# Transformer layers with causal attention and low-rank, looked-up and ternary weights

A Trainium2 kernel in raw Bass, and a series of changes to it. Each change is traced through the code, then its result is given.

The kernel runs a sequence of phases, each with its own semaphores and one instruction stream per engine. In `attention`, eight projection jobs write PSUM banks 2 and 3. Their results are split into three bfloat16 parts, stored to `parts_d`, and loaded back as stacked rows of `aug_q` and `aug_k`, four heads per group and four group slots. A first pass of 38 batches per group computes masked scores on TensorE, and VectorE takes row maxima from them. The negated maxima become extra rows of `aug_q`, so the second pass yields shifted scores in banks 2 to 5, which ScalarE exponentiates into `probs` and TensorE multiplies with the values. Counting semaphores such as `p1_ready`, `p1_max`, `exp_done`, `pv_done` and `loaded` order the engines and the DMAs.

## The inputs

The reference program's inputs, by name, type and shape:

~~~text
L0_attn_a_x: float32 [2, 1024, 256]
L0_attn_a_lora_start_indices: int32 [4]
L0_attn_a_Wq: float32 [256, 256]
L0_attn_a_Aq: float32 [4, 16, 256]
L0_attn_a_Bq: float32 [4, 256, 16]
L0_attn_a_Wk: float32 [256, 256]
L0_attn_a_Ak: float32 [4, 16, 256]
L0_attn_a_Bk: float32 [4, 256, 16]
L0_attn_a_Wv: float32 [256, 256]
L0_attn_a_Av: float32 [4, 16, 256]
L0_attn_a_Bv: float32 [4, 256, 16]
L0_attn_a_Wo: float32 [256, 256]
L0_attn_a_Ao: float32 [4, 16, 256]
L0_attn_a_Bo: float32 [4, 256, 16]
L0_attn_b_Wq: float32 [256, 256]
L0_attn_b_Wk: float32 [256, 256]
L0_attn_b_Wv: float32 [256, 256]
L0_attn_b_Wf: float32 [32, 256]
L0_attn_b_bf: float32 [32]
L0_attn_b_Wo: float32 [256, 256]
L0_ffn_lut: float32 [16]
L0_ffn_gate_idx: int32 [688, 256]
L0_ffn_up_idx: int32 [688, 256]
L0_ffn_down_idx: int32 [256, 688]
L1_attn_a_W_qkv: float32 [256, 768]
L1_attn_a_b_qkv: float32 [768]
L1_attn_a_W_out: float32 [256, 256]
L1_attn_a_b_out: float32 [256]
L1_attn_b_gamma: float32 [256]
L1_attn_b_beta: float32 [256]
L1_attn_b_W_in: float32 [256, 384]
L1_attn_b_b_in: float32 [384]
L1_attn_b_W_out: float32 [128, 256]
L1_attn_b_b_out: float32 [256]
L1_attn_b_W_skip: float32 [256, 256]
L1_attn_b_b_skip: float32 [256]
L1_ffn_W_fc: float32 [1024, 256]
L1_ffn_W_proj: float32 [256, 1024]
~~~

## The kernel

This version passes the check below. Parts that the changes do not touch are left out, as marked.

~~~python
from contextlib import ExitStack
import numpy as np
import concourse.bass as bass
from concourse import mybir
F32 = mybir.dt.float32
BF16 = mybir.dt.bfloat16
I32 = mybir.dt.int32
ACT = mybir.ActivationFunctionType
ALU = mybir.AluOpType
AX = mybir.AxisListType.X
P = 128
BATCH, SEQ, DIM = 2, 1024, 256
TILES = SEQ // P
KD = DIM // P
CHUNK = 512
CHUNKS = SEQ // CHUNK
EPS = 1e-5
N_LORA, RANK = 4, 16
LR = N_LORA * RANK
LUT = 16
INTER = 688
IT = -(-INTER // P)
HIDDEN = 1024
HT = HIDDEN // P
GROUP = 64
SCAN = 128
GH = 4
SLOTS = 4
PAIRS = [(0, 0), (0, 1), (0, 2), (1, 0), (1, 1), (2, 0)]
NP = len(PAIRS)
RUNS = [(0, 3), (3, 2), (5, 1)]
MROW = 96
NEG = -1e30
ONE_PAIR = float(np.array(0x3F803F80, np.uint32).view(np.float32))
class Phase:
    def __init__(self, nc, old):
        self.nc, self.old, self.ctx, self.mine = nc, old, ExitStack(), []
    def sem(self, name):
        s = self.ctx.enter_context(self.nc.semaphore(name))
        self.mine.append(s)
        return s
# ... lines 42 to 44 left out
    def block(self):
        b = self.ctx.enter_context(self.nc.Block())
        return b
# ... lines 48 to 54 left out
def build(nc, io, out, upto=99):
    old = []
    with ExitStack() as ctx:
        def sb(name, shape, dt=F32):
            return ctx.enter_context(nc.sbuf_tensor(name, shape, dt))
# ... lines 60 to 116 left out
        ps = ctx.enter_context(nc.psum_tensor("ps", [P, 8, CHUNK], F32))
        def psb(bank, rows, cols):
            return ps[0:rows, bank, :].bitcast(BF16)[:, 0:cols]
        parts_d = nc.dram_tensor("parts_scratch", [2, KD, 3, P, SEQ], BF16, kind="Internal").ap()
        cparts_d = nc.dram_tensor("gates_scratch", [3, 32, SEQ], BF16, kind="Internal").ap()
        def prologue():
            with Phase(nc, old) as ph:
# ... lines 124 to 128 left out
                NL = KD * 2 * INTER + IT * DIM
                HALF = (NL // 2) // 2 * 2
# ... lines 131 to 140 left out
                NG = 2048 // GROUP
# ... lines 142 to 180 left out
                def _(pool):
                    pool.memset(idx[:, KD * 2 * INTER + (IT - 1) * DIM:NL], 0).then_inc(idx_clear, 1)
                    pool.memset(onesf[:], 1.0)
                    pool.memset(row_no[:], 0.0)
                    for v in range(LUT):
                        pool.wait_ge(picked, 2 * v + 2)
                        if v:
                            pool.wait_ge(pooled, v)
                        if v == 0:
                            pool.tensor_scalar(wL[:, HALF:NL], pick2, 1.0, 0.0, ALU.mult, ALU.add).then_inc(pooled, 1)
                        else:
                            pool.tensor_tensor(wL[:, HALF:NL], wL[:, HALF:NL], pick2, ALU.add).then_inc(pooled, 1)
                    pool.wait_ge(pooled, LUT)
                @block.vector
                def _(dve):
# ... lines 196 to 236 left out
                def _(act):
                    act.wait_ge(ld_fc, 64)
                    act.activation(idb[:], idf[:], ACT.Copy).then_inc(id_ready, 1)
                    act.activation(masks[:], un[:, 0, :], ACT.Copy).then_inc(id_ready, 1)
                    for m in range(2):
                        act.activation(wb[:, m, :], wraw[:, m, :], ACT.Copy).then_inc(absd, 1)
                        act.wait_ge(absd, 2 * m + 1)
                        if m:
                            act.wait_ge(tern_done, 1)
                        act.activation(wabs, wb[:, m, :], ACT.Abs).then_inc(absd, 1)
                    for m in range(2):
                        for j in range(4):
                            q = 4 * m + j
                            act.wait_ge(tr_ready, q + 1)
                            src = psb(q % 2, P, 512).rearrange("p (a b) -> p a b", a=4)
                            if m == 0:
                                dst = w1T[:, :, 2 * j * P:(2 * j + 2) * P].rearrange("p k (i n) -> p k i n", i=2)
                                src = psb(q % 2, P, 512).rearrange("p (k i n) -> p k i n", k=KD, i=2)
                                for k in range(KD):
                                    a = act.activation(dst[:, k], src[:, k], ACT.Copy)
                            else:
                                dst = w2T[:, 2 * j:2 * j + 2, :]
                                a = act.activation(dst, psb(q % 2, P, 512).rearrange("p (i n) -> p i n", i=2), ACT.Copy)
                            a.then_inc(tr_free, 1)
                @block.tensor
                def _(pe):
                    pe.wait_ge(id_ready, 1)
                    for m in range(2):
                        pe.wait_ge(tern_done, m + 1)
                        for j in range(4):
                            q = 4 * m + j
                            if q >= 2:
                                pe.wait_ge(tr_free, q - 1)
                            for k in range(KD):
                                for i in range(2):
                                    if m == 0:
                                        src = wb[:, 0, (2 * j + i) * DIM + k * P:(2 * j + i) * DIM + (k + 1) * P]
                                        at = (k * 2 + i) * P
                                    else:
                                        src = wb[:, 1, k * HIDDEN + (2 * j + i) * P:k * HIDDEN + (2 * j + i + 1) * P]
                                        at = (i * 2 + k) * P
                                    t = pe.transpose(psb(q % 2, P, 1024)[:, at:at + P], src, idb[:])
                            t.then_inc(tr_ready, 1)
        def row_tiles(name, kind, w=None, bias=(), norms=1, store=False, row=None, fill_keys=None):
            with Phase(nc, old) as ph:
                sem = lambda s: ph.sem(f"{name}_{s}")
# ... lines 283 to 293 left out
                def _(sp):
                    ph.clear_old(sp)
                    if kind == "load":
                        xi = io["x"][bass.ds(row, 1), :, :].rearrange("o (t p) n -> p (o t) n", p=P)
                        for t in range(TILES):
                            sp.dma_start(x[:, t, :], xi[:, t, :]).then_inc(x_in[t], 16)
                        sp.dma_start(la, io["loraA"].rearrange("(a r) n -> r a n", r=LR)).then_inc(lora_ld, 16)
                        sp.dma_start(lb, io["loraB"].rearrange("(a r) n -> r a n", r=LR)).then_inc(lora_ld, 16)
                        sp.dma_start(wA[:].rearrange("p a k n -> p (a k) n"),
                                     io["wA"].rearrange("(m p) n -> p m n", p=P)).then_inc(base_ld, 16)
                    if store:
                        xo = out[bass.ds(row, 1), :, :].rearrange("o (t p) n -> p (o t) n", p=P)
                        for t in range(TILES):
                            if kind != "dump":
                                sp.wait_ge(x_new, t + 1)
                            sp.dma_start(xo[:, t, :], x[:, t, :]).then_inc(stored, 16)
                        sp.wait_ge(stored, 16 * TILES)
                if kind == "dump":
                    return
                @block.gpsimd
                def _(pool):
                    if fill_keys:
                        if fill_keys == "gates":
                            pool.memset(arena_k[0:MROW], 0.0).then_inc(filled, 1)
                            pool.wait_ge(filled, 1)
                        pool.memset(arena_k[MROW:MROW + 3], ONE_PAIR).then_inc(filled, 1)
                    for n in range(TILES * len(bias)):
                        t, i = n // len(bias), n % len(bias)
                        if i:
                            pool.wait_ge(biased, n)
                        pool.tensor_tensor(x[:, t, :], x[:, t, :], bias[i], ALU.add).then_inc(biased, 1)
                @block.tensor
                def _(pe):
# ... lines 327 to 332 left out
                    def project(t):
# ... lines 334 to 346 left out
                        for i, (lhsT, rhs) in enumerate(parts):
                            mm = pe.matmul(po, lhsT, rhs, start=(i == 0), stop=(i == len(parts) - 1))
                        mm.then_inc(po_ready, 1)
                    def turn(t):
                        pe.wait_ge(n_ready[norms - 1], t + 1)
# ... lines 352 to 368 left out
                    if kind == "load":
                        pe.wait_ge(lora_masked, 4)
                        for a in range(4):
                            if a:
                                pe.wait_ge(w_ready, a)
                            for k in range(KD):
                                mm = pe.matmul(ps[:, 6, k * DIM:(k + 1) * DIM], la[:, a, k * P:(k + 1) * P], lb[:, a, :],
                                               start=True, stop=True)
                            mm.then_inc(delta_ready, 1)
                @block.vector
                def _(dve):
                    n_chain = [0]
                    def settle(ins):
                        n_chain[0] += 1
                        ins.then_inc(chain, 1)
                        dve.wait_ge(chain, n_chain[0])
                    def residual(t):
                        if kind == "load":
# ... lines 387 to 389 left out
                        if bias:
                            dve.wait_ge(biased, len(bias) * (t + 1))
                        po = ps[:, t % 2, 0:DIM]
                        if kind == "tern":
# ... lines 394 to 438 left out
                def _(act):
                    def keep_in(t):
                        act.wait_ge(turned_in, t + 1)
                        if t >= 2:
                            act.wait_ge(po_ready, t - 1)
                        act.activation(attnT[:, t % 2].rearrange("p k n -> p (k n)"), ps[:, 2 + t % 2, 0:DIM],
                                       ACT.Copy).then_inc(attnT_ready, 1)
                    def root(t, j):
                        act.wait_ge(var_ready[j], t + 1)
                        act.activation(sd[:, j, t:t + 1], var[:, j, t:t + 1], ACT.Sqrt).then_inc(sd_ready[j], 1)
                    def keep_out(t):
                        act.wait_ge(pt_ready, t + 1)
                        tok = slice(t * P, (t + 1) * P)
                        a = act.activation(xnT[:, :, tok], ps[:, 4 + t % 2, 0:DIM].rearrange("p (k n) -> p k n", k=KD), ACT.Copy)
                        if norms == 2:
                            for k in range(KD):
                                a = act.activation(uT[:, k, tok], ps[:, 4 + t % 2, (2 + k) * P:(3 + k) * P], ACT.Identity,
                                                   scale=gb[:, 0, k:k + 1], bias=gb[:, 1, k:k + 1])
                        a.then_inc(pt_free, 1)
                    lag = 2 + norms
                    if kind == "attn":
                        keep_in(0)
                    for t in range(TILES + lag):
                        if kind == "attn" and t + 1 < TILES:
                            keep_in(t + 1)
                        if norms and t < TILES:
                            root(t, 0)
                        if norms == 2 and 1 <= t < TILES + 1:
                            root(t - 1, 1)
                        if norms and t >= lag:
                            keep_out(t - lag)
        def lut_hidden(name):
            with Phase(nc, old) as ph:
# ... lines 472 to 476 left out
                def _(sp):
                    ph.clear_old(sp)
                @block.tensor
                def _(pe):
                    for n, (i, c) in enumerate(jobs):
                        r, tok = min(P, INTER - i * P), slice(c * CHUNK, (c + 1) * CHUNK)
                        if n >= 4:
                            pe.wait_ge(h_ready, n - 3)
                        for g in range(2):
                            for k in range(KD):
                                mm = pe.matmul(ps[0:r, bank(n) + g, :], wgu[:, k, g * INTER + i * P:g * INTER + i * P + r],
                                               xnT[:, k, tok], start=(k == 0), stop=(k == KD - 1))
                        mm.then_inc(gu_ready, 1)
                @block.scalar
                def _(act):
                    for n, (i, c) in enumerate(jobs):
                        r = min(P, INTER - i * P)
                        act.wait_ge(gu_ready, n + 1)
                        if n >= 4:
                            act.wait_ge(h_ready, n - 3)
                        act.activation(probs[0:r, n % 4, 0, :], ps[0:r, bank(n), :], ACT.Silu).then_inc(silu_ready, 1)
                @block.vector
                def _(dve):
                    for n, (i, c) in enumerate(jobs):
                        r, tok = min(P, INTER - i * P), slice(c * CHUNK, (c + 1) * CHUNK)
                        dve.wait_ge(silu_ready, n + 1)
                        dve.tensor_tensor(hT[0:r, i, tok], ps[0:r, bank(n) + 1, :], probs[0:r, n % 4, 0, :],
                                          ALU.mult).then_inc(h_ready, 1)
        def tern_hidden(name):
            with Phase(nc, old) as ph:
# ... lines 507 to 511 left out
                def _(sp):
                    ph.clear_old(sp)
                @block.tensor
                def _(pe):
                    def sums(c):
                        pe.wait_ge(sq_ready, HT * (c + 1))
                        for t in range(c * TILES // CHUNKS, (c + 1) * TILES // CHUNKS):
                            for m in range(HT):
                                mm = pe.matmul(ps[:, 7, t:t + 1], hsq[:, m, t * P:(t + 1) * P], onesf[:, 0:1],
                                               start=(m == 0), stop=(m == HT - 1))
                        mm.then_inc(ms_ready, 1)
                    for n, (m, c) in enumerate(jobs):
                        if n >= 4:
                            pe.wait_ge(h_ready, n - 3)
                        for k in range(KD):
                            mm = pe.matmul(ps[:, n % 4, :], w1T[:, k, m * P:(m + 1) * P], xnT[:, k, c * CHUNK:(c + 1) * CHUNK],
                                           start=(k == 0), stop=(k == KD - 1))
                        mm.then_inc(f_ready, 1)
                    for c in range(CHUNKS):
                        sums(c)
# ... lines 532 to 537 left out
                def _(act):
                    for n, (m, c) in enumerate(jobs):
                        act.wait_ge(f_ready, n + 1)
                        if n >= 4:
                            act.wait_ge(h_ready, n - 3)
                        act.activation(probs[:, n % 4, 0, :], ps[:, n % 4, :], ACT.Relu).then_inc(relu_ready, 1)
                        if n:
                            square(act, n - 1)
                    square(act, len(jobs) - 1)
                    act.wait_ge(chain, 1)
                    act.activation(rms[:, 1, :], rms[:, 0, :], ACT.Sqrt).then_inc(root_ready, 1)
                @block.vector
                def _(dve):
                    for n, (m, c) in enumerate(jobs):
                        dve.wait_ge(relu_ready, n + 1)
                        dve.scalar_tensor_tensor(out=hT[:, m, c * CHUNK:(c + 1) * CHUNK], in0=ps[:, n % 4, :], scalar=0.0,
                                                 in1=probs[:, n % 4, 0, :], op0=ALU.max, op1=ALU.mult).then_inc(h_ready, 1)
                    dve.wait_ge(ms_ready, CHUNKS)
                    dve.tensor_scalar(rms[:, 0, :], ps[:, 7, 0:TILES], 1.0 / HIDDEN, float(np.finfo(np.float32).eps),
                                      ALU.mult, ALU.add).then_inc(chain, 1)
                    dve.wait_ge(root_ready, 1)
                    dve.reciprocal(rms[:, 2, :], rms[:, 1, :]).then_inc(chain, 1)
        def scan():
            with Phase(nc, old) as ph:
# ... lines 562 to 569 left out
                def _(sp):
                    ph.clear_old(sp)
                @block.tensor
                def _(pe):
                    for c in range(CHUNKS):
                        for e in order:
                            for k in range(KD):
                                mm = pe.matmul(ps[:, 3 * c + e, :], win[:, k, e * SCAN:(e + 1) * SCAN],
                                               uT[:, k, c * CHUNK:(c + 1) * CHUNK], start=(k == 0), stop=(k == KD - 1))
                            mm.then_inc(g_ready, 1)
                @block.scalar
                def _(act):
                    for c in range(CHUNKS):
                        tok = slice(c * CHUNK, (c + 1) * CHUNK)
                        act.wait_ge(g_ready, 3 * c + 1)
                        act.activation(alpha[:, tok], ps[:, 3 * c, :], ACT.Sigmoid, bias=bin_[:, 0:1]).then_inc(gate_done, 1)
                        act.wait_ge(g_ready, 3 * c + 3)
                        act.activation(tc[:, tok], ps[:, 3 * c + 2, :], ACT.Tanh, bias=bin_[:, 2:3]).then_inc(gate_done, 1)
                @block.vector
                def _(dve):
                    for c in range(CHUNKS):
                        tok = slice(c * CHUNK, (c + 1) * CHUNK)
                        dve.wait_ge(gate_done, 2 * c + 1)
                        dve.tensor_scalar(oma[:, tok], alpha[:, tok], -1.0, 1.0, ALU.mult, ALU.add).then_inc(one_minus, 1)
                        dve.wait_ge(g_ready, 3 * c + 2)
                        dve.scalar_tensor_tensor(out=ab[:, tok], in0=ps[:, 3 * c + 1, :], scalar=bin_[:, 1:2], in1=alpha[:, tok],
                                                 op0=ALU.add, op1=ALU.mult).then_inc(ab_ready, 1)
                        dve.wait_ge(one_minus, c + 1)
                        dve.wait_ge(ab_ready, c + 1)
                        dve.tensor_tensor_scan(hs[:, tok], oma[:, tok], ab[:, tok],
                                               hs[:, c * CHUNK - 1:c * CHUNK] if c else 0.0, ALU.mult, ALU.add).then_inc(h_ready, 1)
                        dve.wait_ge(gate_done, 2 * c + 2)
                        dve.wait_ge(h_ready, c + 1)
                        dve.tensor_tensor(yT[:, tok], hs[:, tok], tc[:, tok], ALU.mult).then_inc(y_ready, 1)
        PASS1 = []
        for half in range(2):
            for t in range(4 * half, TILES):
                n = min(P * (t + 1) - CHUNK * half, CHUNK)
                per = CHUNK // n if CHUNK // n != 3 else 2
                for h0 in range(0, GH, per):
                    PASS1.append((half, n, h0, per, t, t // 4 == half))
        PASS2 = [(c, j) for c in range(CHUNKS) for j in range(4 * (c + 1))]
        AHEAD = 0.2
        width = [(c + 1) * CHUNK - max(c * CHUNK, j * P) for c, j in PASS2]
        ends = [(sum(width[:k]) + width[k] * (i + 1) / 4) / sum(width) for k in range(len(PASS2)) for i in range(4)]
        DEAL = [[[] for _ in range(4)] for _ in PASS2]
        EARLY = 0
        for b in range(len(PASS1)):
            due = (b + 1) / len(PASS1) - AHEAD
            ahead = 1 if due > 0 else 2
            EARLY += ahead == 2
            at = min(i for i, e in enumerate(ends) if e > due + ahead - 1 - 1e-9)
            DEAL[at // 4][at % 4].append((ahead, b))
        LAST_MAX = max(k for k in range(len(PASS2)) for p in DEAL[k] if (1, len(PASS1) - 1) in p)
        TURN_MAX = LAST_MAX + 1
        JOBS = [(a, dt, c) for dt in range(KD) for c in range(CHUNKS) for a in range(2)]
        FIRST = len(JOBS) // KD
        done = lambda n: [("rot", n), ("rem1", n), ("rem2", n)]
        ORDER = [("qk", 0)]
        for n in range(1, 6):
            ORDER += [("qk", n)] + done(n - 1) + [("v", t) for t in (2 * n - 8, 2 * n - 7) if t >= 0]
        rest = [("qk", 6)] + done(5) + [("v", 4), ("qk", 7)] + done(6) + [("v", 5)] + done(7) + [("v", 6), ("v", 7)]
        for b in range(len(PASS1)):
            ORDER.append(("max", b))
            if b % 2 == 1 and rest:
                ORDER.append(rest.pop(0))
        ORDER += rest
        def attention(name, d, w, scale=1.0, q_scale=None, rope=False, bias=False, gates=False):
            heads = DIM // d
            groups = heads // GH
            in_tile = P // d
            M = d + 1
            rows1 = MROW
            rows2 = MROW + 3
            with Phase(nc, old) as ph:
                sem = lambda s: ph.sem(f"{name}_{s}")
                (p_ready, f_ready, r_ready, cos_ready, roped, src_ready, cast1, rem1, cast2, rem2, v_ready, v_kept,
                 z_ready, ones, gact, gdve, gstored) = (
                    sem(s) for s in ("p_ready", "f_ready", "r_ready", "cos_ready", "rope", "src_ready", "cast1", "rem1", "cast2",
                                     "rem2", "v_ready", "v_kept", "z_ready", "ones", "gact", "gdve", "gstored"))
                stored = [sem("stored_even"), sem("stored_odd")]
                loaded = [sem(f"loaded{s}") for s in range(SLOTS)]
                placed = [sem(f"placed{s}") for s in range(2)]
                filled, p1_ready, p1_max, mp_ready, turned, misc_free, mT_ready = (
                    sem(s) for s in ("filled", "p1_ready", "p1_max", "mp_ready", "turned", "misc_free", "mT_ready"))
                p2_ready, exp_done, pv_done, u_ready, normed, chain, clean = (
                    sem(s) for s in ("p2_ready", "exp_done", "pv_done", "u_ready", "normed", "chain", "clean"))
                block = ph.block()
                vh = v_aug[:, :, 0:heads * M].rearrange("p t (h e) -> p t h e", e=M)
                n_load = 2 * len(RUNS) + (1 if gates else 0)
                QK, ROT, V, ACC, MISC = 2, 4, 6, 6, 7
                two = lambda a: a.rearrange("p (b n) -> p b n", b=2)
                stage, stage_t = probs[:].rearrange("p a b n -> p (a b n)"), attn_tok[:].rearrange("p t n -> p (t n)")
                f, fcos, fsin, fsrc = (two(stage[:, i * 1024:(i + 1) * 1024]) for i in range(4))
                if not rope:
                    fsrc = f
                rem = u_sb
                pt = stage_t[:, 0:1536].bitcast(BF16).rearrange("p (b r n) -> p b r n", b=2, r=3)
                g_log, g_min, g_cum = (stage[0:32, i * SEQ:(i + 1) * SEQ] for i in (1, 2, 3))
# ... lines 669 to 672 left out
                def _(sp):
                    ph.clear_old(sp)
                    def store(n):
                        a, dt, c = JOBS[n]
                        sp.wait_ge(cast1, n + 1)
                        sp.wait_ge(cast2, n + 1)
                        sp.wait_ge(rem2, n + 1)
                        sp.dma_start(parts_d[a, dt, :, :, c * CHUNK:(c + 1) * CHUNK].rearrange("r p n -> p r n"),
                                     pt[:, n % 2]).then_inc(stored[n % 2], 16)
                    def load(g):
                        s, dt, h0 = g % SLOTS, g * GH // in_tile, g * GH % in_tile
                        if g >= SLOTS:
                            sp.wait_ge(p2_ready, 2 * len(PASS2) * (g - SLOTS + 1))
                        src = lambda side: parts_d[side, dt].rearrange("r (e h) t -> r e h t", h=in_tile)[:, :, h0:h0 + GH, :]
                        for part, (r, n) in enumerate(RUNS):
                            sp.dma_start(aug_q[r * d:(r + n) * d, s, :, :],
                                         src(0)[part].unsqueeze(0).to_broadcast([n, d, GH, SEQ])).then_inc(loaded[s], 16)
                            sp.dma_start(aug_k[r * d:(r + n) * d, s, :, :],
                                         src(1)[0:n].rearrange("r e h t -> (r e) h t")).then_inc(loaded[s], 16)
                        if gates:
                            if g == 0:
                                sp.wait_ge(gdve, 7)
                                sp.dma_start(cparts_d.rearrange("r p n -> p r n"), g_pt).then_inc(gstored, 16)
                                sp.wait_ge(gstored, 16)
                            sp.dma_start(aug_k[NP * d:NP * d + 3, s, :, :], cparts_d[:, g * GH:(g + 1) * GH, :]).then_inc(loaded[s], 16)
                    def place(g):
                        sp.wait_ge(mT_ready, g + 1)
                        sp.dma_start(aug_q[MROW:MROW + 3, g % SLOTS, :, :], mT[0:96, g % 2, :]).then_inc(placed[g % 2], 16)
                    for n in range(FIRST):
                        store(n)
                    for b in range(2):
                        sp.wait_ge(stored[b], 16 * FIRST // 2)
                    if gates:
                        sp.wait_ge(filled, 1)
                    for g in range(2):
                        load(g)
                    for n in range(FIRST, len(JOBS)):
                        store(n)
                    for b in range(2):
                        sp.wait_ge(stored[b], 16 * len(JOBS) // 2)
                    for g in range(2, SLOTS):
                        load(g)
                    place(0)
                    for g in range(groups):
                        if g + 1 < groups:
                            place(g + 1)
                        if g + SLOTS < groups:
                            load(g + SLOTS)
                @block.gpsimd
                def _(pool):
                    pool.memset(vh[:, :, :, 0:1], 1.0).then_inc(ones, 1)
                    if gates:
                        pool.wait_ge(ones, 1)
                        pool.memset(arena_q[0:MROW], ONE_PAIR).then_inc(filled, 1)
                    if rope:
                        for n, (a, dt, c) in enumerate(JOBS):
                            pool.wait_ge(f_ready, n + 1)
                            if n >= 2:
                                pool.wait_ge(src_ready, n - 1)
                            pool.tensor_tensor(fcos[:, n % 2], f[:, n % 2], cs[:, 0, c * CHUNK:(c + 1) * CHUNK],
                                               ALU.mult).then_inc(cos_ready, 1)
                @block.tensor
                def _(pe):
                    n1, n2, n_misc = [0], [0], [0]
                    def pass1(g, b):
                        half, n, h0, per, t, masked = PASS1[b]
                        i = n1[0]
                        n1[0] += 1
                        s = g % SLOTS
                        if b == 0:
                            pe.wait_ge(loaded[s], 16 * n_load * (g // SLOTS + 1))
                        if i >= 2:
                            pe.wait_ge(p1_max, i - 1)
                        bank = ps[:, i % 2, 0:per * n].rearrange("p (h n) -> p h n", h=per)
                        for h in range(per):
                            mm = pe.matmul(bank[:, h, :], aug_q[0:rows1, s, h0 + h, t * P:(t + 1) * P],
                                           aug_k[0:rows1, s, h0 + h, half * CHUNK:half * CHUNK + n],
                                           start=(h == 0), stop=(h == per - 1 and not masked), skip_group_check=True)
                        if masked:
                            mm = pe.matmul(bank[:, :, n - P:n], idb[:], mask_q.unsqueeze(1).to_broadcast([P, per, P]),
                                           start=False, stop=True, skip_group_check=True)
                        mm.then_inc(p1_ready, 1)
                    def pass2(g, k, pair):
                        c, j = PASS2[k]
                        s, q0 = g % SLOTS, max(c * CHUNK, j * P)
                        N = (c + 1) * CHUNK - q0
                        if k == 0 and pair == 0:
                            pe.wait_ge(placed[g % 2], 16 * (g // 2 + 1))
                        i = n2[0]
                        n2[0] += 1
                        if i >= 2:
                            pe.wait_ge(exp_done, i - 1)
                        for a in range(2):
                            h, bank = 2 * pair + a, 2 + 2 * (i % 2) + a
                            mm = pe.matmul(ps[:, bank, 0:N], aug_k[0:rows2, s, h, j * P:(j + 1) * P],
                                           aug_q[0:rows2, s, h, q0:q0 + N], start=True, stop=(j < 4 * c))
                            if j >= 4 * c:
                                mm = pe.matmul(ps[:, bank, 0:P], idb[:], mask_k, start=False, stop=True)
                        mm.then_inc(p2_ready, 1)
                    def values(g, k, pair):
                        c, j = PASS2[k]
                        q0 = max(c * CHUNK, j * P)
                        N = (c + 1) * CHUNK - q0
                        step = g * len(PASS2) + k
                        chunk = 2 * g + c
                        pe.wait_ge(exp_done, 2 * step + pair + 1)
                        if j == 0 and pair == 0 and chunk >= 1:
                            pe.wait_ge(u_ready, chunk)
                        if step == 0:
                            pe.wait_ge(clean, 1)
                        for h in (2 * pair, 2 * pair + 1):
                            i = 2 * step + pair
                            mm = pe.matmul(ps[32 * h:32 * h + M, ACC, q0 - c * CHUNK:CHUNK], vh[:, j, g * GH + h, :],
                                           probs[:, i % 4, h % 2, 0:N], start=(j == 0), stop=(j == 4 * c + 3))
                        mm.then_inc(pv_done, 1)
                    def turn_out(g, c):
                        pe.wait_ge(u_ready, 2 * g + c + 1)
                        if n_misc[0]:
                            pe.wait_ge(misc_free, n_misc[0])
# ... lines 792 to 795 left out
                    def turn_max(g):
                        pe.wait_ge(mp_ready, g + 1)
                        if g == 0:
                            pe.wait_ge(v_kept, TILES)
                        if n_misc[0]:
                            pe.wait_ge(misc_free, n_misc[0])
                        n_misc[0] += 1
                        pe.transpose(psb(MISC, 96, P), mparts[:].rearrange("p r h t -> p (r h t)"), idb[:]).then_inc(turned, 1)
                    def gate_scores():
                        for c in range(CHUNKS):
                            for k in range(KD):
                                mm = pe.matmul(ps[0:32, V + c, :], wf[:, k, :], xnT[:, k, c * CHUNK:(c + 1) * CHUNK],
                                               start=(k == 0), stop=(k == KD - 1))
                            mm.then_inc(z_ready, 1)
                    def project(n):
                        a, dt, c = JOBS[n]
                        if n >= 2:
                            pe.wait_ge(f_ready, n - 1)
                        for k in range(KD):
                            mm = pe.matmul(ps[:, QK + n % 2, :], w[:, a, k, dt * P:(dt + 1) * P], xnT[:, k, c * CHUNK:(c + 1) * CHUNK],
                                           start=(k == 0), stop=(k == KD - 1))
                        mm.then_inc(p_ready, 1)
                    def rotate(n):
                        pe.wait_ge(f_ready, n + 1)
                        if n >= 2:
                            pe.wait_ge(roped, n - 1)
                        pe.matmul(ps[:, ROT + n % 2, :], rot[:], f[:, n % 2], start=True, stop=True).then_inc(r_ready, 1)
                    def token_values(t):
                        if gates and t == 0:
# ... lines 825 to 828 left out
                        for k in range(KD):
                            mm = pe.matmul(ps[:, V + t % 2, 0:DIM], xnT[:, k, t * P:(t + 1) * P], w[:, 2, k, :],
                                           start=(k == 0), stop=(k == KD - 1))
                        mm.then_inc(v_ready, 1)
                    for what, n in ORDER:
                        if what == "qk":
                            project(n)
                            if n == 1 and gates:
                                gate_scores()
                        elif what == "rot" and rope:
                            rotate(n)
                        elif what == "v":
                            token_values(n)
                        elif what == "max":
                            pass1(0, n)
                    turn_max(0)
                    pe.wait_ge(f_ready, len(JOBS))
                    if rope:
                        pe.wait_ge(roped, len(JOBS))
                    for b in range(EARLY):
                        pass1(1, b)
                    for g in range(groups):
                        for k in range(len(PASS2)):
                            before = (g, k - 1) if k else (g - 1, len(PASS2) - 1)
                            for place in range(4):
                                if place < 2:
                                    pass2(g, k, place)
                                elif before[0] >= 0:
                                    values(*before, place - 2)
                                for ahead, b in DEAL[k][place]:
                                    if g + ahead < groups:
                                        pass1(g + ahead, b)
                            if k == 5:
                                turn_out(g, 0)
# ... lines 863 to 870 left out
                def _(act):
                    n2 = [0]
                    def project(n):
# ... lines 874 to 881 left out
                        if a == 0 and q_scale is not None:
                            kw["scale"] = q_scale
                        act.activation(f[:, n % 2], ps[:, QK + n % 2, :], ACT.Identity, **kw).then_inc(f_ready, 1)
                    def cast_hi(n):
                        act.wait_ge(src_ready if rope else f_ready, n + 1)
                        if n >= 2:
                            act.wait_ge(stored[n % 2], 16 * (n // 2))
# ... lines 889 to 906 left out
                    for what, n in ORDER:
# ... lines 908 to 915 left out
                        elif what == "v" and not bias:
                            keep_values(n)
                    act.wait_ge(rem2, len(JOBS))
                    if gates:
                        act.wait_ge(gdve, 7)
                    def keep(g, c):
                        act.wait_ge(pv_done, 2 * (g * len(PASS2) + 4 * (1 + 2 * c)))
                        if 2 * g + c >= 2:
                            act.wait_ge(normed, 2 * g + c - 1)
                        act.activation(u_sb[:, c, :], ps[:, ACC, :], ACT.Copy).then_inc(u_ready, 1)
                    for g in range(groups):
                        for k, (c, j) in enumerate(PASS2):
                            N = (c + 1) * CHUNK - max(c * CHUNK, j * P)
                            for pair in range(2):
                                i = n2[0]
                                n2[0] += 1
                                act.wait_ge(p2_ready, i + 1)
                                if i >= 4:
                                    act.wait_ge(pv_done, i - 3)
                                b = 2 + 2 * (i % 2)
                                act.activation(probs[:, i % 4, :, 0:N], ps[:, b:b + 2, 0:N], ACT.Exp, scale=scale).then_inc(exp_done, 1)
                            if k == 4:
                                keep(g, 0)
# ... lines 939 to 942 left out
                def _(dve):
                    n1, n_chain, n_turned = [0], [0], [0]
                    def settle(ins):
                        n_chain[0] += 1
                        ins.then_inc(chain, 1)
                        dve.wait_ge(chain, n_chain[0])
                    def maxima(g, b):
                        half, n, h0, per, t, masked = PASS1[b]
                        i = n1[0]
                        n1[0] += 1
                        dve.wait_ge(p1_ready, i + 1)
                        dve.tensor_reduce(mx[:, g % 2, half, t, h0:h0 + per],
                                          ps[:, i % 2, 0:per * n].rearrange("p (h n) -> p h n", h=per), AX, ALU.max).then_inc(p1_max, 1)
                    def minus_max(g):
                        dve.wait_ge(p1_max, n1[0])
                        m = mx[:, g % 2]
                        settle(dve.tensor_tensor(m[:, 0, 4:, :], m[:, 0, 4:, :], m[:, 1, 4:, :], ALU.max))
                        settle(dve.tensor_scalar(nm[:], m[:, 0].rearrange("p t h -> p h t"), -1.0, None, ALU.mult))
                        if g:
                            dve.wait_ge(mT_ready, g)
                        settle(dve.tensor_copy(mparts[:, 0], nm[:]))
                        settle(dve.tensor_tensor(nres[:], nm[:], mparts[:, 0], ALU.subtract))
                        settle(dve.tensor_copy(mparts[:, 1], nres[:]))
                        dve.tensor_tensor(mparts[:, 2], nres[:], mparts[:, 1], ALU.subtract).then_inc(mp_ready, 1)
                    def keep_max(g):
# ... lines 968 to 974 left out
                    def normalise(g, c):
# ... lines 976 to 979 left out
                        if g == 0 and c == 0:
                            for b in range(2):
                                dve.wait_ge(stored[b], 16 * len(JOBS) // 2)
                        dst = attn_tok[:, 4 * c:4 * c + 4, g * GH * d:(g + 1) * GH * d].rearrange("p t (h e) -> p t h e", h=GH)
                        dve.tensor_tensor(dst, o[:, :, :, 1:M], rec[:].unsqueeze(3).to_broadcast([P, 4, GH, d]), ALU.mult).then_inc(normed, 1)
                        dve.wait_ge(normed, 2 * g + c + 1)
                        dve.engine_nop().then_inc(misc_free, 1)
                    def source(n):
                        c = JOBS[n][2]
                        dve.wait_ge(r_ready, n + 1)
                        dve.tensor_tensor(fsin[:, n % 2], ps[:, ROT + n % 2, :], cs[:, 1, c * CHUNK:(c + 1) * CHUNK],
                                          ALU.mult).then_inc(roped, 1)
                        dve.wait_ge(roped, n + 1)
                        dve.wait_ge(cos_ready, n + 1)
                        if n >= 2:
# ... lines 995 to 1043 left out
                    dve.wait_ge(v_kept, TILES)
                    dve.memset(ps[:, ACC, :], 0.0).then_inc(clean, 1)
                    minus_max(0)
                    keep_max(0)
# ... lines 1048 to 1114 left out
def lay_out(i):
    g = {k: np.asarray(v) for k, v in i.items()}
    a, b, c, s = (lambda n, p=p: g[p + n] for p in ("L0_attn_a_", "L0_attn_b_", "L1_attn_a_", "L1_attn_b_"))
    T = lambda m: np.ascontiguousarray(m.T)
# ... lines 1119 to 1147 left out
def kernel(**inputs):
# ... lines 1149 to 1152 left out
    io = {n: nc.dram_tensor(f"in_{n}", v.shape, mybir.dt.from_np(v.dtype), kind="ExternalInput").ap() for n, v in arrays.items()}
    out = nc.dram_tensor("out_x", (BATCH, SEQ, DIM), F32, kind="ExternalOutput").ap()
# ... lines 1155 to 1158 left out
~~~

## The check

Each version is built for the chip and then run in the instruction-level simulator with its race detector on. The run must end, and the outputs must be finite and agree with the reference within bounds. A version can fail by a data race (a PSUM bank conflict among them), a semaphore race, a deadlock, NaN or inf, wrong values, a read of memory that it has not written, or a refusal by the build. The simulator fills memory that was never written with NaN and refuses most reads of bytes that still belong to an earlier tile.

## Change 1, to the kernel above

~~~diff
--- before.py
+++ after.py
@@ -628,12 +628,16 @@
         ORDER = [("qk", 0)]
         for n in range(1, 6):
             ORDER += [("qk", n)] + done(n - 1) + [("v", t) for t in (2 * n - 8, 2 * n - 7) if t >= 0]
-        rest = [("qk", 6)] + done(5) + [("v", 4), ("qk", 7)] + done(6) + [("v", 5)] + done(7) + [("v", 6), ("v", 7)]
+        ORDER += [("qk", 6)] + done(5) + [("v", 4), ("qk", 7)] + done(6) + [("v", 5)] + done(7)
+        rest = [("v", 6), ("v", 7)]
         for b in range(len(PASS1)):
             ORDER.append(("max", b))
-            if b % 2 == 1 and rest:
+            if b % 3 == 2 and rest:
                 ORDER.append(rest.pop(0))
-        ORDER += rest
+        START = len(PASS1) + EARLY
+        p1_bank = lambda i: i % 6 if i < START else (i - START) % 2
+        def p1_before(i):
+            return max((j for j in range(max(0, i - 8), i) if p1_bank(j) == p1_bank(i)), default=-1) + 1
         def attention(name, d, w, scale=1.0, q_scale=None, rope=False, bias=False, gates=False):
             heads = DIM // d
             groups = heads // GH
@@ -704,10 +708,10 @@
                         sp.wait_ge(stored[b], 16 * FIRST // 2)
                     if gates:
                         sp.wait_ge(filled, 1)
-                    for g in range(2):
-                        load(g)
+                    load(0)
                     for n in range(FIRST, len(JOBS)):
                         store(n)
+                    load(1)
                     for b in range(2):
                         sp.wait_ge(stored[b], 16 * len(JOBS) // 2)
                     for g in range(2, SLOTS):
@@ -741,9 +745,13 @@
                         s = g % SLOTS
                         if b == 0:
                             pe.wait_ge(loaded[s], 16 * n_load * (g // SLOTS + 1))
-                        if i >= 2:
-                            pe.wait_ge(p1_max, i - 1)
-                        bank = ps[:, i % 2, 0:per * n].rearrange("p (h n) -> p h n", h=per)
+                        if i == 2:
+                            pe.wait_ge(f_ready, len(JOBS))
+                            if rope:
+                                pe.wait_ge(roped, len(JOBS))
+                        if p1_before(i):
+                            pe.wait_ge(p1_max, p1_before(i))
+                        bank = ps[:, p1_bank(i), 0:per * n].rearrange("p (h n) -> p h n", h=per)
                         for h in range(per):
                             mm = pe.matmul(bank[:, h, :], aug_q[0:rows1, s, h0 + h, t * P:(t + 1) * P],
                                            aug_k[0:rows1, s, h0 + h, half * CHUNK:half * CHUNK + n],
@@ -842,11 +850,9 @@
                         elif what == "max":
                             pass1(0, n)
                     turn_max(0)
-                    pe.wait_ge(f_ready, len(JOBS))
-                    if rope:
-                        pe.wait_ge(roped, len(JOBS))
                     for b in range(EARLY):
                         pass1(1, b)
+                    pe.wait_ge(p1_max, START)
                     for g in range(groups):
                         for k in range(len(PASS2)):
                             before = (g, k - 1) if k else (g - 1, len(PASS2) - 1)
~~~

The change finishes the projection jobs before the maxima begin, spreads the early `pass1` batches over six PSUM banks through `p1_bank`, and moves `load(1)` behind the remaining stores. Two things are to be checked: whether `maxima` reads for each batch the bank that `pass1` filled, and whether banks 2 to 5 have been drained by their `project` and `rotate` readers before `pass1` writes them.

`pass1` now writes batch i into `ps[:, p1_bank(i), 0:per * n]`, and below `START` = 38 + 7 = 45 that bank is i % 6. `maxima` still reads `ps[:, i % 2, 0:per * n]`. The two agree for batches 0 and 1; batch 2 lies in bank 2 and batch 4 in bank 4, yet both are read from bank 0.

Before batch 2, PE waits for eight `f_ready`, sent by ScalarE's reads of banks 2 and 3, and with `rope` for eight `roped`, sent by VectorE's reads of banks 4 and 5. Those banks are drained.

Batch 6 returns to bank 0. `p1_before(6)` finds batch 0, so PE waits only for `p1_max` 1. VectorE can then still be reducing batch 4 out of bank 0, released by `p1_ready` 5. The PSUM page of the Trainium skill calls two engines in one bank and quadrant a collision, reads included. The maxima also come from other batches' scores, but that could show only later, in the exponentials or the outputs; the unordered bank access is met first.

Verdict: it fails with a data race.

Result: the version failed with a data race.

~~~text
PsumBankConflict: PSUM bank conflict (core 0): PE WRITE(ps) and the earlier DVE READ(ps) both use PSUM bank 0, partitions 0-31, and nothing orders them: the earlier instruction is DVE instruction #158 and engine PE is only synchronized with DVE instructions through #154. Two engines may not access one 2048-byte PSUM bank within the same 32-partition quadrant at the same time, reads included and whether or not their bytes overlap (here partitions 0-127 on DVE and 0-127 on PE): the bank is one single-ported RAM per partition and the hardware does not arbitrate. On trn2 the NEFF runs to completion and NRT reports TRAINIUM_NC_ERROR_TYPE_PSUM_COLLISION (NRT_EXEC_COMPLETED_WITH_ERR, code 1004), a colliding read can return corrupted data and a colliding Activation or DVE write is mostly dropped; measured for every pairing of a PE write, an Activation read or write and a DVE read or write in one block, clean across quadrants and across banks. Order the two with a semaphore wait, or put them on different banks. (neuron-cc's scheduler fences such pairs, in a pass concourse does not run; Tile serializes the accesses to each PSUM bank.)
[cut]
~~~

## Change 2, to the kernel above

~~~diff
--- before.py
+++ after.py
@@ -628,12 +628,16 @@
         ORDER = [("qk", 0)]
         for n in range(1, 6):
             ORDER += [("qk", n)] + done(n - 1) + [("v", t) for t in (2 * n - 8, 2 * n - 7) if t >= 0]
-        rest = [("qk", 6)] + done(5) + [("v", 4), ("qk", 7)] + done(6) + [("v", 5)] + done(7) + [("v", 6), ("v", 7)]
+        ORDER += [("qk", 6)] + done(5) + [("v", 4), ("qk", 7)] + done(6) + [("v", 5)] + done(7)
+        rest = [("v", 6), ("v", 7)]
         for b in range(len(PASS1)):
             ORDER.append(("max", b))
-            if b % 2 == 1 and rest:
+            if b % 3 == 2 and rest:
                 ORDER.append(rest.pop(0))
-        ORDER += rest
+        START = len(PASS1) + EARLY
+        p1_bank = lambda i: i % 6 if i < START else (i - START) % 2
+        def p1_before(i):
+            return max((j for j in range(max(0, i - 8), i) if p1_bank(j) == p1_bank(i)), default=-1) + 1
         def attention(name, d, w, scale=1.0, q_scale=None, rope=False, bias=False, gates=False):
             heads = DIM // d
             groups = heads // GH
@@ -704,10 +708,10 @@
                         sp.wait_ge(stored[b], 16 * FIRST // 2)
                     if gates:
                         sp.wait_ge(filled, 1)
-                    for g in range(2):
-                        load(g)
+                    load(0)
                     for n in range(FIRST, len(JOBS)):
                         store(n)
+                    load(1)
                     for b in range(2):
                         sp.wait_ge(stored[b], 16 * len(JOBS) // 2)
                     for g in range(2, SLOTS):
@@ -741,9 +745,13 @@
                         s = g % SLOTS
                         if b == 0:
                             pe.wait_ge(loaded[s], 16 * n_load * (g // SLOTS + 1))
-                        if i >= 2:
-                            pe.wait_ge(p1_max, i - 1)
-                        bank = ps[:, i % 2, 0:per * n].rearrange("p (h n) -> p h n", h=per)
+                        if i == 2:
+                            pe.wait_ge(f_ready, len(JOBS))
+                            if rope:
+                                pe.wait_ge(roped, len(JOBS))
+                        if p1_before(i):
+                            pe.wait_ge(p1_max, p1_before(i))
+                        bank = ps[:, p1_bank(i), 0:per * n].rearrange("p (h n) -> p h n", h=per)
                         for h in range(per):
                             mm = pe.matmul(bank[:, h, :], aug_q[0:rows1, s, h0 + h, t * P:(t + 1) * P],
                                            aug_k[0:rows1, s, h0 + h, half * CHUNK:half * CHUNK + n],
@@ -842,11 +850,9 @@
                         elif what == "max":
                             pass1(0, n)
                     turn_max(0)
-                    pe.wait_ge(f_ready, len(JOBS))
-                    if rope:
-                        pe.wait_ge(roped, len(JOBS))
                     for b in range(EARLY):
                         pass1(1, b)
+                    pe.wait_ge(p1_max, START)
                     for g in range(groups):
                         for k in range(len(PASS2)):
                             before = (g, k - 1) if k else (g - 1, len(PASS2) - 1)
@@ -952,7 +958,7 @@
                         n1[0] += 1
                         dve.wait_ge(p1_ready, i + 1)
                         dve.tensor_reduce(mx[:, g % 2, half, t, h0:h0 + per],
-                                          ps[:, i % 2, 0:per * n].rearrange("p (h n) -> p h n", h=per), AX, ALU.max).then_inc(p1_max, 1)
+                                          ps[:, p1_bank(i), 0:per * n].rearrange("p (h n) -> p h n", h=per), AX, ALU.max).then_inc(p1_max, 1)
                     def minus_max(g):
                         dve.wait_ge(p1_max, n1[0])
                         m = mx[:, g % 2]
~~~

The change completes the projection jobs before the maxima, rotates early first-pass batches through six PSUM banks in both `pass1` and `maxima`, and issues `load(1)` after the later stores. Two things are to be checked: whether the `f_ready` and `roped` waits at the third batch free banks 2 to 5, and whether `p1_before` and the wait for `START` cover every bank's last `maxima` read.

The projections write banks `QK + n % 2`, 2 and 3, and the ScalarE activation that reads each sends `f_ready`. Rotations write `ROT + n % 2`, 4 and 5, and VectorE's `fsin` product sends `roped`. `ORDER` lists all eight of each ahead of `("max", 0)`, so PE has issued everything behind both counts when it stops at `i == 2`. Eight increments mean eight finished reads. Batches 0 and 1 use banks 0 and 1, so batch 2 is the first to enter the freed banks; value tiles stay in 6 and 7.

`START` is 38 + 7 = 45. From batch 6 to 44, `p1_before(i)` is i - 5, which covers batch i - 6 in the same bank, and `maxima` reads that same `p1_bank(i)`. Batch 45 re-enters bank 0 and waits for 43, covering batch 42; batch 46 waits for 44, covering batch 43; later batches wait for i - 1. Banks 2, 3, 4 and 5 last hold batches 44, 39, 40 and 41. `pe.wait_ge(p1_max, START)` covers all four before `pass2` writes there.

Verdict: it passes the check.

Result: the version passed the check.

## Change 3, to the kernel above

~~~diff
--- before.py
+++ after.py
@@ -628,12 +628,16 @@
         ORDER = [("qk", 0)]
         for n in range(1, 6):
             ORDER += [("qk", n)] + done(n - 1) + [("v", t) for t in (2 * n - 8, 2 * n - 7) if t >= 0]
-        rest = [("qk", 6)] + done(5) + [("v", 4), ("qk", 7)] + done(6) + [("v", 5)] + done(7) + [("v", 6), ("v", 7)]
+        ORDER += [("qk", 6)] + done(5) + [("v", 4), ("qk", 7)] + done(6) + [("v", 5)] + done(7)
+        rest = [("v", 6), ("v", 7)]
         for b in range(len(PASS1)):
             ORDER.append(("max", b))
-            if b % 2 == 1 and rest:
+            if b % 3 == 2 and rest:
                 ORDER.append(rest.pop(0))
-        ORDER += rest
+        START = len(PASS1) + EARLY
+        p1_bank = lambda i: i % 6 if i < START else (i - START) % 2
+        def p1_before(i):
+            return max((j for j in range(max(0, i - 8), i) if p1_bank(j) == p1_bank(i)), default=-1) + 1
         def attention(name, d, w, scale=1.0, q_scale=None, rope=False, bias=False, gates=False):
             heads = DIM // d
             groups = heads // GH
~~~

The change reorders `ORDER` so all projection jobs finish before the first maximum, leaves two value tiles among the maxima, and defines `START`, `p1_bank` and `p1_before` without using them. Two things are to be checked: whether the last jobs' casts can get their `pt` slots while SP still has `load(0)` and `load(1)` ahead of the later stores, and whether `ORDER` holds every value tile exactly once.

`pt` has two halves, and `cast_hi(n)` waits for `stored[n % 2]` to reach `16 * (n // 2)`. Jobs 4 and 5 need 32, which stores 0 to 3 supply ahead of the loads. Jobs 6 and 7 need 48, which stores 4 and 5 supply. SP reaches these after issuing `load(0)` and `load(1)`: both have g below `SLOTS`, so neither waits for `p2_ready`, and SP does not wait for their data. With `gates`, `load(0)` waits for `gdve`; its scores leave PE right after job 1, and jobs up to 5 need no store behind the loads. The slots are released without any maximum having run.

The loop over n adds tiles 0 and 1 at n = 4 and tiles 2 and 3 at n = 5. The next line adds 4 and 5. `rest` holds 6 and 7, popped at b = 2 and b = 5 of 38, so dropping `ORDER += rest` loses nothing. `v_kept` can reach `TILES`. `pass1` and `maxima` both keep bank `i % 2`, and the new helpers are never called.

Verdict: it passes the check.

Result: the version passed the check.

## Change 4, on top of change 2

~~~diff
--- before.py
+++ after.py
@@ -708,10 +708,10 @@
                         sp.wait_ge(stored[b], 16 * FIRST // 2)
                     if gates:
                         sp.wait_ge(filled, 1)
-                    load(0)
+                    for g in range(2):
+                        load(g)
                     for n in range(FIRST, len(JOBS)):
                         store(n)
-                    load(1)
                     for b in range(2):
                         sp.wait_ge(stored[b], 16 * len(JOBS) // 2)
                     for g in range(2, SLOTS):
~~~

The change issues `load(1)` directly after `load(0)` again, ahead of the stores from `FIRST` on, and keeps the six-bank first pass. Two things are to be checked: whether the part of `parts_d` that `load(1)` reads is written wholly by the first `FIRST` stores, and whether the later stores, now queued behind both loads, can still release `pt` to the jobs that precede the first `pass1`.

`load(1)` takes `dt` = 4 // `in_tile`. The six product row groups of `d` rows must end by `MROW` = 96, so `d` is at most 16, `in_tile` is at least 8, and `dt` is 0. `JOBS` has `dt` outermost, so jobs 0 to 3 are `dt` 0 with both sides and both chunks. SP waits for `stored[b]` to reach 32 on each of the two semaphores, two full stores apiece, before either load. All of `parts_d[:, 0]` has landed by then. With `gates`, `cparts_d` has landed too, since `load(0)` waits for `gstored` 16.

Behind both loads, stores 4 and 5 wait for `cast1`, `cast2` and `rem2` of jobs 4 and 5. Those jobs reuse `pt` halves at `stored` count 32, already reached. Jobs 6 and 7 need 48, which stores 4 and 5 give. `load(1)` adds no wait to SP: g is below `SLOTS`, and the `gdve` and `gstored` waits stand under `if g == 0`. So all eight jobs finish without any `pass1`, and the `f_ready` and `roped` waits at `i == 2` are met.

Verdict: it passes the check.

Result: the version passed the check.
